# A change to a kernel

A Trainium2 kernel in raw Bass. Each change is traced through the code before it is run; then its result is given, and at the end why.

## The inputs

The reference program's inputs, by name, type and shape:

~~~text
x: float32 [8, 100, 256]
ctx_2048: float32 [8, 1444, 256]
mask_1xSxS2_ff0: float32 [1, 100, 1444]
g_xattn: float32 [2]
g_ffn: float32 [2]
L0_xattn_Wq: float32 [256, 2048]
L0_xattn_bq: float32 [2048]
L0_xattn_Wk: float32 [256, 512]
L0_xattn_bk: float32 [512]
L0_xattn_Wv: float32 [256, 512]
L0_xattn_bv: float32 [512]
L0_xattn_Wo: float32 [2048, 256]
L0_xattn_qn_w: float32 [128]
L0_xattn_kn_w: float32 [128]
L0_ffn_gate_weight: float32 [8, 256]
L0_ffn_wi: float32 [8, 256, 1024]
L0_ffn_wo: float32 [8, 1024, 256]
L1_xattn_Wq: float32 [256, 256]
L1_xattn_bq: float32 [256]
L1_xattn_Wkv: float32 [256, 512]
L1_xattn_bkv: float32 [512]
L1_xattn_Wp: float32 [256, 256]
L1_xattn_bp: float32 [256]
L1_ffn_Wr: float32 [8, 256]
L1_ffn_Wg: float32 [8, 176, 256]
L1_ffn_Wu: float32 [8, 176, 256]
L1_ffn_Wd: float32 [8, 256, 176]
L1_ffn_Wsg: float32 [352, 256]
L1_ffn_Wsu: float32 [352, 256]
L1_ffn_Wsd: float32 [256, 352]
~~~

## The kernel

This version passes the check below. Parts that the changes do not touch are left out, as marked.

~~~python
from contextlib import ExitStack
import itertools
import numpy as np
import concourse.bass as bass
from concourse import mybir
F32 = mybir.dt.float32
BF16 = mybir.dt.bfloat16
I16 = mybir.dt.int16
I32 = mybir.dt.int32
ALU = mybir.AluOpType
ACT = mybir.ActivationFunctionType
AX = mybir.AxisListType
P = 128
BANK = 512
B = 8
S = 100
T = B * S
NT = -(-T // P)
TR = T - (NT - 1) * P
SE = 1444
D = 256
DC = D // P
# ... lines 23 to 25 left out
ROUND = 12582912.0
class Space:
    def __init__(self, nc, ctx, stage):
        self.nc, self.ctx, self.stage, self.sems = nc, ctx, stage, []
        ctx.callback(self.release)
    def release(self):
        if self.sems:
            self.nc.clear_and_free_semaphores(self.sems)
            self.nc.all_engine_barrier()
    def sb(self, name, shape, dt=F32):
        return self.ctx.enter_context(self.nc.sbuf_tensor(f"{self.stage}_{name}", shape, dt))
    def ps(self, name, shape, dt=F32):
        return self.ctx.enter_context(self.nc.psum_tensor(f"{self.stage}_{name}", shape, dt))
    def sem(self, name):
        self.sems.append(self.nc.alloc_semaphore(f"{self.stage}_{name}"))
        return self.sems[-1]
class Chain:
    def __init__(self, eng, sem, base=0):
        self.eng, self.sem, self.base, self.n = eng, sem, base, 0
    def __call__(self, ins):
        self.n += 1
        ins.then_inc(self.sem, 1)
        self.eng.wait_ge(self.sem, self.base + self.n)
# ... lines 49 to 56 left out
        sp = Space(nc, ctx, "const")
        zeroed, made = sp.sem("zeroed"), sp.sem("made")
        block = ctx.enter_context(nc.Block())
        @block.gpsimd
        def _(pool):
            pool.memset(ident[:, :], 0.0).then_inc(zeroed, 1)
            pool.wait_ge(zeroed, 1)
            pool.affine_select(out=ident[:, :], in_=ident[:, :], compare_op=ALU.not_equal, fill=1.0, base=0,
                               pattern=[[-1, P]], channel_multiplier=1).then_inc(made, 1)
            pool.memset(ones[:, :], 1.0).then_inc(made, 1)
def layer_norm(nc, stage, ident, xres, xnT, xrow=None, x_src=None, g_src=None, gates=None, add_src=None, gate=None):
# ... lines 68 to 70 left out
        sp = Space(nc, ctx, stage)
        y = xrow if xrow is not None else sp.sb("y", [P, NT, D])
        junk = sp.sb("junk", [P, 2, D])
        add = sp.sb("add", [P, NT, D]) if add_src is not None else None
# ... lines 75 to 78 left out
        (g_in, cleared, summed, dve_own, mean_done, squared, var_done, sqrted, normed, turned, evac) = (sp.sem(n) for n in names)
        x_in = [sp.sem(f"x_in{i}") for i in range(3)]
        block = ctx.enter_context(nc.Block())
# ... lines 82 to 143 left out
        def _(pe):
            for j, (h, c) in enumerate(TURNS):
                for n in range(*HALVES[h]):
                    rows = P if n < NT - 1 else TR
                    at = (n - 4 * h) * P
                    if c == 0:
                        pe.wait_ge(normed, n + 1)
                    mm = pe.transpose(xt[j][:, at:at + rows], y[0:rows, n, c * P:(c + 1) * P],
                                      ident[0:rows, 0:rows])
                mm.then_inc(turned, 1)
NH, NKV, HD = 16, 4, 128
KC = -(-SE // P)
KR = SE - (KC - 1) * P
SOFT = float(HD) ** -0.5
def attention0(nc, ident, ones, xnT, ctxT, maskT, Wq, bq, Wk, bkT, Wv, bvT, Wo, qn_w, kn_w, out):
# ... lines 159 to 166 left out
    ORDER = (1, 2, 0)
    rows_of = lambda c: P if c < KC - 1 else KR
    rows_in = lambda n: P if n < NT - 1 else TR
    with ExitStack() as ctx:
        sp = Space(nc, ctx, "a0")
# ... lines 172 to 180 left out
        cx = sp.sb("cx", [P, 2, DC, SE])
# ... lines 182 to 191 left out
        wq = big[:, 0:4096].rearrange("p (c n) -> p c n", c=DC)
# ... lines 193 to 195 left out
        qst = sp.sb("qst", [P, 3, NH])
# ... lines 197 to 206 left out
        psum = sp.ps("banks", [P, 8, BANK])
# ... lines 208 to 220 left out
        block = ctx.enter_context(nc.Block())
# ... lines 222 to 407 left out
        def _(dve):
# ... lines 409 to 481 left out
            def subtract(s):
# ... lines 483 to 527 left out
        def _(act):
# ... lines 529 to 570 left out
            def deviations(s):
# ... lines 572 to 575 left out
                act.activation(ksd[0:KR, KC - 1:KC], MB[0:KR, KC - 1:KC], ACT.Sqrt, bias=eps[0:KR, :],
                               scale=1.0 / HD).then_inc(k_sd, 1)
# ... lines 578 to 632 left out
def moe0(nc, ident, ones, xres, gate_col, xnT, xrow, gateT, wi, wo):
    HC = I0 // P
    W4 = 4 * CAP
    NS = 4
    with ExitStack() as ctx:
        sp = Space(nc, ctx, "m0")
        gw = sp.sb("gw", [P, DC, E0])
        before = sp.sb("before", [P, P])
# ... lines 641 to 652 left out
        psum = sp.ps("banks", [P, 8, BANK])
# ... lines 654 to 660 left out
        w_in = [sp.sem(f"w_in{j}") for j in range(NS)]
        block = ctx.enter_context(nc.Block())
# ... lines 663 to 665 left out
        def _(pool):
            pool.memset(before[:, :], 1.0).then_inc(pool_own, 1)
            pool.iota(slot_no[:, :], [[1, CAP]], 0, 0, allow_small_or_imprecise_dtypes=True).then_inc(set_up, 1)
            pool.iota(index_weight[:, :, :], [[0, NT], [-1, E0]], E0, 0,
                      allow_small_or_imprecise_dtypes=True).then_inc(set_up, 1)
            pool.memset(gate[:, 0], 0.0).then_inc(set_up, 1)
            pool.wait_ge(pool_own, 1)
            pool.affine_select(out=before[:, :], in_=before[:, :], compare_op=ALU.is_gt, fill=0.0, base=0,
                               pattern=[[1, P]], channel_multiplier=-1).then_inc(set_up, 1)
        @block.sync
        def _(sync):
            sync.dma_start(gw[:, :, :], gateT.rearrange("(c p) e -> p c e", p=P)).then_inc(loaded, 16)
            for i in range(0, E0 // NS):
                for j in range(NS):
                    sync.wait_ge(e_ready, NS * i + j + 1)
                    sync.dma_start(wi_t[:, j, :, :],
                                   wi[NS * i + j].rearrange("(c p) n -> p c n", p=P)).then_inc(w_in[j], 16)
                    sync.dma_start(wo_t[:, j, :, :],
                                   wo[NS * i + j].rearrange("(c p) n -> p c n", p=P)).then_inc(w_in[j], 16)
        @block.vector
        def _(dve):
# ... lines 687 to 733 left out
        def _(act):
# ... lines 735 to 745 left out
        def _(pe):
# ... lines 747 to 813 left out
NROUT = E1 * F1 // P
NCH1 = -(-(E1 * F1 + FS1) // P)
TH = T // 2
def moe1(nc, ident, xres, gate_col, xnT, WrT, Wgu, Wd, out):
    ORDER = list(range(NROUT, NCH1)) + list(range(NROUT))
# ... lines 819 to 823 left out
    rows_of = lambda n: P if n < NT - 1 else TR
    with ExitStack() as ctx:
        sp = Space(nc, ctx, "m1")
# ... lines 827 to 841 left out
        psum = sp.ps("banks", [P, 8, BANK])
# ... lines 843 to 850 left out
        block = ctx.enter_context(nc.Block())
        @block.gpsimd
        def _(pool):
# ... lines 854 to 869 left out
        def _(sync):
            sync.dma_start(gw[:, :, :], WrT.rearrange("(c p) e -> p c e", p=P)).then_inc(loaded, 16)
            for c in ORDER:
                sync.dma_start(wgu[:, c], Wgu[c]).then_inc(wgu_in[c], 16)
            sync.dma_start(wd[:, :, :], Wd.rearrange("c p d -> p c d")).then_inc(wd_in, 16)
            for n in range(NT):
                sync.wait_ge(o_done, n + 1)
                sync.dma_start(out[n * P:n * P + rows_of(n), :], res[0:rows_of(n), n, :]).then_inc(stored, 16)
            sync.wait_ge(stored, 16 * NT)
        @block.scalar
        def _(act):
# ... lines 881 to 894 left out
        def _(dve):
# ... lines 896 to 907 left out
            for i, (c, half) in enumerate(STEPS):
                to = gu[:, c, half * TH:(half + 1) * TH]
# ... lines 910 to 923 left out
        def _(pe):
# ... lines 925 to 967 left out
H1, HD1 = 16, 16
F16 = mybir.dt.float16
U8 = mybir.dt.uint8
NR = 4
RK = B * SE // NR
CH = 2 * -(-RK // (2 * P))
CR = (RK - (CH - 2) * P) // 2
# ... lines 975 to 1035 stand in the diff
                if r:
                    sync.wait_ge(cx_used, NM * (r - 1) + m + 1)
                at = m * BANK
# ... lines 1039 to 1151 stand in the diff
            mm.then_inc(vt_ready, 1)
            pe.wait_ge(vd_done, 1)
            for k in range(DC):
                mm = pe.matmul(xps[:, 1, k * P:(k + 1) * P], ones[:, :], vdiag[:, k, :], start=True, stop=True)
# ... lines 1156 to 1187 stand in the diff
                act.copy(vint[:, j % 2].rearrange("p h c d -> p c h d"),
                         vi[:, j % 2].rearrange("p c (h d) -> p c h d", h=H1)).then_inc(v_done, 1)
        @block.vector
        def _(dve):
            own = Chain(dve, own_)
# ... lines 1193 to 1226 stand in the diff
                    dve.wait_ge(split, t - 1)
                dve.tensor_tensor(by_head(kh), by_head(kq), scale(1), ALU.mult).then_inc(khat_done, 1)
                if t and t % 3 == 0:
                    magnitudes(t - 1)
            magnitudes(NU - 1)
# ... lines 1232 to 1349 stand in the diff
    UW = (3 * BANK, RK - 3 * BANK)
    UAT = (0, 3 * BANK)
    NU = 2 * NR
    VLAG = 2 * NU + 2
# ... lines 1354 to 1368 left out
    with ExitStack() as ctx:
        sp = Space(nc, ctx, "a1")
        kb = sp.sb("kb", [P, 2, RK], F16)
        vb = sp.sb("vb", [P, 2, NR * CH, HD1], BF16)
        qb = sp.sb("qb", [P, 2, NR, T], F16)
# ... lines 1374 to 1383 stand in the diff
        pt = sp.sb("pt", [P, NR, NB, 2, P], BF16)
        mx = sp.sb("mx", [P, 2, NU])
        nb = sp.sb("nb", [P, 2])
        sums = sp.sb("sums", [P, 3, QT1, NR])
        osc = sp.sb("osc", [P, 2, QT1])
        ao = sp.sb("ao", [P, NT, C])
        wp = sp.sb("wp", [P, DC, D])
        aoT = sc[:, 0, 0:DC * T].rearrange("p (c t) -> p c t", c=DC)
# ... lines 1392 to 1403 stand in the diff
        pt_in = [sp.sem(f"pt_in{g}") for g in range(NR)]
        block = ctx.enter_context(nc.Block())
        rng = lambda g: slice(32 * g, 32 * g + 32)
        def from_one(eng, sem, value):
            if value > 0:
                eng.wait_ge(sem, value)
        @block.sync
# ... lines 1411 to 1417 stand in the diff
                    sync.dma_start(qb[rng(g), par, g, :], q_dram[h]).then_inc(kv_in[par], 16)
                sync.dma_start(vb[:, par].rearrange("p c d -> p (c d)"),
                               v_dram[h].rearrange("p c d -> p (c d)")).then_inc(kv_in[par], 16)
# ... lines 1421 to 1427 stand in the diff
                    sync.wait_ge(pv_done, NR * left_at[lt - 1] + g + 1)
                sync.dma_start(vl[:, :, g * CH:(g + 1) * CH, :].rearrange("p h c d -> p h (c d)"),
                               v_dram[4 * lt:4 * lt + 4, :, g * CH:(g + 1) * CH, :].rearrange("h p c d -> p h (c d)")
                               ).then_inc(vl_in, 16)
            def turn(t, g):
                wait_apart(sync, exp_done, NR * t + g + 1, passed)
                if t:
                    wait_apart(sync, conv_done, NR * (t - 1) + g + 1, passed)
                sync.dma_start_transpose(pp[:, g], pi[:, g, :].bitcast(I16)).then_inc(pt_in[g], 16)
            left_loads = {}
            for lt in range(NLEFT):
                begin = left_at[lt - 1] + 4 if lt else 2
# ... lines 1440 to 1452 stand in the diff
            sync.wait_ge(set_up, 1)
            for t in range(NTILE):
                for g in range(NR):
                    turn(t, g)
                kind, h, qt = order[t]
                if kind == "main" and qt == 1 and h + 1 < H1:
                    if t >= 2:
                        wait_apart(sync, pv_done, NR * (t - 1), passed)
                    head(h + 1)
                if t in left_loads:
                    load, lt, g = left_loads[t]
                    load(lt, g)
        @block.gpsimd
        def _(pool):
            pool.memset(qb[:, 1], 0.0).then_inc(q_cleared[1], 1)
            pool.memset(pi[:, :, RK:], 0).then_inc(set_up, 1)
            for t in range(NTILE):
                for g in range(NR):
                    wait_apart(pool, pt_in[g], 16 * (t + 1), passed)
                    if t:
                        wait_apart(pool, pv_done, NR * (t - 1) + g + 1, passed)
                    pool.tensor_scalar(pt[:, g], pp[:, g].bitcast(U8).rearrange("p b (q s) -> p b s q", s=2),
                                       1.0, 0.0, ALU.mult, ALU.add).then_inc(conv_done, 1)
        @block.scalar
        def _(act):
            for t in range(NTILE):
                j = group_at[t]
                act.wait_ge(bias_done, t + 1)
                if j >= 3:
                    act.wait_ge(o_own, 2 * j - 5)
                for g in range(NR):
                    if t:
                        wait_apart(act, pt_in[g], 16 * t, passed)
                    act.activation(pi[:, g, 0:RK], sc[:, (NR * t + g) % NPAIR, :], ACT.Exp,
                                   bias=nb[:, t % 2:t % 2 + 1], scale=1.0,
                                   accum_out=sums[:, j % 3, order[t][2], g:g + 1]).then_inc(exp_done, 1)
# ... lines 1489 to 1497 stand in the diff
            def bias(t):
                dve.wait_ge(max_found, t + 1)
                if t >= 2:
                    dve.wait_ge(exp_done, NR * (t - 1))
                dve.tensor_scalar(nb[:, t % 2:t % 2 + 1], top[:, t % 2:t % 2 + 1], -1.0, LN255,
                                  ALU.mult, ALU.add).then_inc(bias_done, 1)
            def sum_up(j):
                dve.tensor_reduce(osc[:, 0, 0:groups[j][3]], sums[:, j % 3, 0:groups[j][3], :], AX.X, ALU.add).then_inc(o_own, 1)
# ... lines 1506 to 1508 left out
            def outputs(j):
                kind, h, first, count = groups[j]
# ... lines 1511 to 1565 left out
        def _(pe):
# ... lines 1567 to 1596 left out
            def weigh(what, tile, u):
                values, to = what
# ... lines 1599 to 1650 left out
                                   start=(c == 0), stop=(c == DC - 1))
                mm.then_inc(res_ready, 1)
def build_program(nc, a, out):
    def dram(name, shape, dt=F32):
# ... lines 1655 to 1664 stand in the diff
        constants(nc, ident, ones)
        xres, gates = sp.sb("xres", [P, NT, D]), sp.sb("gates", [P, 4])
        g_src = [a[n][0:1, i:i + 1] for i in range(2) for n in ("g_xattn", "g_ffn")]
        layer_norm(nc, "ln0", ident, xres, xnT, x_src=a["x"], g_src=g_src, gates=gates)
        attention0(nc, ident, ones, xnT, a["ctxT"], a["maskT"], a["Wq0"], a["bq0"], a["Wk0"], a["bk0T"], a["Wv0"],
                   a["bv0T"], a["Wo0"], a["qn_w"], a["kn_w"], add0.rearrange("(b s) d -> b s d", b=B))
        with nc.sbuf_tensor("all_xrow", [P, NT, D], F32) as xrow:
# ... lines 1672 to 1680 stand in the diff
    row = lambda v: v.reshape(1, -1)
    col = lambda v: v.reshape(-1, 1)
    pad = np.zeros((NCH1 * P - E1 * F1 - FS1, D), np.float32)
    rows = lambda routed, shared: np.concatenate([routed.reshape(E1 * F1, D), shared, pad]).reshape(NCH1, P, D)
# ... lines 1685 to 1711 left out
~~~

## The check

Each version is built for the chip and then run in the instruction-level simulator with its race detector on. The run must end, and the outputs must be finite and agree with the reference within bounds. A version can fail by a data race, a semaphore race, a deadlock, NaN or inf, wrong values, a read of memory that it has not written, or a refusal by the build. The simulator fills memory that was never written with NaN and refuses most reads of bytes that still belong to an earlier tile. The race detector takes semaphore waits and drains, with what follows from them, as order. Queue order serves between TensorE's matmuls and transposes, except in the row-tile case below; on another engine it does not order a compute instruction's write after an earlier compute instruction's read, whatever the distance. It also counts as data races, when nothing orders them, two engines on one PSUM bank and 32-partition quadrant, reads included; two matmuls from different row tiles of one tiling mode into one bank and quadrant; and two Pool instructions in which different Q7 cores both read or both write the same 16 partitions, the cores being counted from each operand's start partition. A wait on an engine's compute instruction covers its earlier compute instructions. Most reads of SBUF or PSUM bytes last written under another tensor's name are refused, padding included.

## Change 1, to the kernel above

~~~diff
--- before.py
+++ after.py
@@ -975,61 +975,78 @@
 NM = -(-RK // BANK)
 LW = RK - (NM - 1) * BANK
 LN255 = float(np.log(255.0))
+QSCALE = float(HD1) ** -0.5
 QT1 = T // P
 NMAIN = H1 * QT1
 NLEFT = H1 // 4
 NTILE = NMAIN + NLEFT
-def kv1(nc, ident, ones, ctxT, Wkv, bkv, k_dram, v_dram, sv_dram):
+def kvq1(nc, ident, ones, xres, gate_col, bp, xnT, Wq, bq, ctxT, Wkv, bkv, sq, svc, q_dram, k_dram, v_dram):
     NPAIR = CH // 2
     NU = NR * NPAIR
     assert NPAIR == 2 * NM
     rows_in = lambda t: P if t % NPAIR < NPAIR - 1 else CR
-    def keys_of(u, c):
-        at = 2 * u * P
-        return slice(at + c * P, at + (c + 1) * P) if u < NPAIR - 1 else slice(at + c, RK, 2)
+    keys_in = lambda t: (2, P) if t % NPAIR < NPAIR - 1 else (1, 2 * CR)
+    def key_block(u, c):
+        at = 2 * u * P + c * P
+        return slice(at, min(at + P, RK))
+    def value_block(u, c):
+        return slice(2 * u * P + c, min(2 * (u + 1) * P, RK), 2)
     C = H1 * HD1
-    NPIECE, ON_POOL = 8, (6, 7)
+    NPIECE = 8
     PC = NR * CH // NPIECE
-    ORDER = (0, 1, 6, 2, 3, 4, 7, 5)
+    NS = 4
     with ExitStack() as ctx:
         sp = Space(nc, ctx, "kv")
         w = sp.sb("w", [P, DC, 2 * C])
         bias = sp.sb("bias", [P, 2 * C])
-        brest = sp.sb("brest", [P, 2, C])
-        bsplit = sp.sb("bsplit", [P, C], BF16)
+        brest = sp.sb("brest", [P, 2, 2 * C])
+        bsplit = sp.sb("bsplit", [P, 2 * C], BF16)
+        wq = sp.sb("wq", [P, DC, C])
+        qbias = sp.sb("qbias", [P, C])
+        bpb = sp.sb("bpb", [P, D])
         ones16 = sp.sb("ones16", [P, P], BF16)
         cx = sp.sb("ctx", [P, DC, RK])
         vrow = sp.sb("vrow", [P, NR * CH, C])
-        vraw = sp.sb("vraw", [P, 2, 2, C])
         vi = sp.sb("vi", [P, 2, PC, C], I16)
-        vint = sp.sb("vint", [P, 4, H1, PC, HD1], BF16)
+        vint = sp.sb("vint", [P, 2, H1, PC, HD1], BF16)
         ki = sp.sb("ki", [P, 2, 2 * C], I16)
         kst = sp.sb("kst", [P, 2, 3, 2 * H1])
         khat = sp.sb("khat", [P, 2, 2 * C])
-        ksplit = sp.sb("ksplit", [P, 2, 2, H1, 2, HD1], F16)
-        kT = sp.sb("kT", [P, 2, 4, BANK], F16)
+        ksplit = sp.sb("ksplit", [P, NS, 4, 2, 4, 2, HD1], F16)
+        kT = sp.sb("kT", [P, NS, 4, 2 * P], F16)
         vabs = sp.sb("vabs", [P, 2, C])
-        vcol = sp.sb("vcol", [P, DC, 3])
+        vcol = sp.sb("vcol", [P, DC, 2])
+        later = vrow[:, 3 * CH:4 * CH, :].rearrange("p c n -> p (c n)")
+        q = later[:, 0:NT * C].rearrange("p (n c) -> p n c", n=NT)
+        qst = later[:, 1792:1792 + 3 * NT * H1].rearrange("p (i n h) -> p i n h", i=3, n=NT)
+        qi = later[:, 2200:2200 + NT * C // 2].bitcast(I16).rearrange("p (n c) -> p n c", n=NT)
+        qrep = later[:, 3100:3100 + NT * C].bitcast(F16).rearrange("p (n h s d) -> p n h s d", n=NT, h=H1, s=2)
+        qT = sp.sb("qT", [P, NT, 4, P], F16)
         vdiag = sp.sb("vdiag", [P, DC, P])
         vsc = sp.sb("vsc", [P, C])
-        id16 = sp.sb("id16", [P, P], F16)
-        kps = sp.ps("kp", [P, 2, 2, C])
-        vps = sp.ps("vp", [P, 2, 2, C])
-        tps = sp.ps("tp", [P, 2, 2, 4, P], F16)
+        kps = sp.ps("kp", [P, 3, 2, C])
+        vps = sp.ps("vp", [P, 3, 2, C])
         xps = sp.ps("xp", [P, 2, BANK])
-        names = ("w_in", "cx_used", "k_ready", "v_ready", "k_read", "v_evac", "v_added", "own", "khat_done",
-                 "hi_done", "split", "turned", "t_evac", "vm_ready", "vt_ready", "vd_done", "vs_ready", "vsc_done", "stored",
-                 "id_done", "v_cleared", "b_split", "vi_done", "vp_done", "vp_round", "v_done", "sv_done", "passed")
-        (w_in, cx_used, k_ready, v_ready, k_read, v_evac, v_added, own_, khat_done,
-         hi_done, split, turned, t_evac, vm_ready, vt_ready, vd_done, vs_ready, vsc_done, stored,
-         id_done, v_cleared, b_split, vi_done, vp_done, vp_round, v_done, sv_done, passed) = (sp.sem(n) for n in names)
+        names = ("w_in", "cx_used", "k_ready", "v_ready", "k_read", "v_evac", "own", "khat_done",
+                 "hi_done", "split", "vm_ready", "vt_ready", "vd_done", "vs_ready", "vsc_done",
+                 "v_cleared", "b_split", "vi_done", "v_done",
+                 "wq_in", "bp_in", "bp_own", "q_cleared", "q_ready", "q_evac", "q_scaled", "q_int", "q_rep", "q_turned", "q_stored")
+        (w_in, cx_used, k_ready, v_ready, k_read, v_evac, own_, khat_done,
+         hi_done, split, vm_ready, vt_ready, vd_done, vs_ready, vsc_done,
+         v_cleared, b_split, vi_done, v_done,
+         wq_in, bp_in, bp_own, q_cleared, q_ready, q_evac, q_scaled, q_int, q_rep, q_turned, q_stored) = (sp.sem(n) for n in names)
         cx_in = [sp.sem(f"cx_in{m}") for m in range(NM)]
-        stored_k = [sp.sem(f"stored_k{i}") for i in range(2)]
+        turned = [sp.sem(f"turned{i}") for i in range(NS)]
+        stored_k = [sp.sem(f"stored_k{i}") for i in range(NS)]
         stored_v = [sp.sem(f"stored_v{i}") for i in range(2)]
         block = ctx.enter_context(nc.Block())
         width = [BANK] * (NM - 1) + [LW]
+        q_rows = lambda n: P if n < NT - 1 else TR
+        q_out = [kps[:, n // 2, n % 2, :] for n in range(NT - 1)] + [vps[:, 0, 0, :]]
         @block.sync
         def _(sync):
+            sync.dma_start(wq[:, :, :], Wq.rearrange("(c p) n -> p c n", p=P)).then_inc(wq_in, 16)
+            sync.dma_start(qbias[:, :], bq.to_broadcast([P, C])).then_inc(wq_in, 16)
             sync.dma_start(bias[:, :], bkv.to_broadcast([P, 2 * C])).then_inc(w_in, 16)
             sync.dma_start(w[:, :, :], Wkv.rearrange("(c p) n -> p c n", p=P)).then_inc(w_in, 16)
             def load(r, m):
@@ -1039,113 +1056,118 @@
                 sync.dma_start(cx[:, :, at:at + width[m]],
                                ctxT[:, :, r * RK + at:r * RK + at + width[m]].rearrange("c p n -> p c n")
                                ).then_inc(cx_in[m], 16)
-            def store(r, m):
-                sync.wait_ge(t_evac, NPAIR * r + 2 * (m + 1))
+            def turn(t):
+                sync.wait_ge(split, t + 1)
+                if t >= NS:
+                    sync.wait_ge(stored_k[t % NS], 16 * (t // NS))
+                sync.dma_start_transpose(kT[:, t % NS].rearrange("p q (c n) -> p (q c) n", c=2),
+                                         ksplit[:, t % NS].rearrange("p q c h s d -> p (q c h s d)")
+                                         ).then_inc(turned[t % NS], 16)
+            def store(t):
+                r, u = divmod(t, NPAIR)
+                count, n = keys_in(t)
+                sync.wait_ge(turned[t % NS], 16 * (t // NS + 1))
+                sync.dma_start(k_dram[:, r, :, 2 * u * P:2 * u * P + count * n].rearrange("q p n -> p q n"),
+                               kT[:, t % NS, :, 0:count * n]).then_inc(stored_k[t % NS], 16)
+            def queries():
+                sync.wait_ge(q_scaled, 1)
                 for i in range(4):
-                    dst = k_dram.rearrange("(q i) (g r) n -> i g r q n", i=4, g=NR)
-                    dst = dst[i, r, :, :, m * BANK:m * BANK + width[m]]
-                    sync.dma_start(dst, kT[32 * i:32 * i + 32, m % 2, :, 0:width[m]]).then_inc(stored_k[m % 2], 16)
+                    sync.dma_start(sq[32 * i:32 * i + 32, NMAIN:NTILE],
+                                   qst[0:TR, 1, NT - 1, :].rearrange("t (l i) -> i t l", i=4)[i],
+                                   allow_slow_non_contiguous=True).then_inc(q_stored, 16)
+                sync.wait_ge(q_rep, NT)
+                sync.dma_start_transpose(qT[:, :, :, :].rearrange("p n q t -> p (n q) t"),
+                                         qrep.rearrange("p n h s d -> p (n h s d)")).then_inc(q_turned, 16)
+                sync.wait_ge(q_turned, 16)
+                for q4 in range(4):
+                    to = q_dram[4 * q4:4 * q4 + 4].rearrange("h p t -> (h p) t")
+                    sync.dma_start(to[:, 0:(NT - 1) * P].rearrange("p (n t) -> p n t", t=P), qT[:, 0:NT - 1, q4, :]
+                                   ).then_inc(q_stored, 16)
+                    sync.dma_start(to[:, (NT - 1) * P:T], qT[:, NT - 1, q4, 0:TR]).then_inc(q_stored, 16)
             for m in range(NM):
                 load(0, m)
-            for r in range(0, NR - 1):
-                for m in range(NM):
-                    store(r, m)
-                    load(r + 1, m)
-            for m in range(NM):
-                store(NR - 1, m)
-            sync.wait_ge(sv_done, 1)
-            sync.dma_start(sv_dram.rearrange("(c p) a -> p c a", p=P), vcol[:, :, 1:2],
-                           allow_slow_non_contiguous=True).then_inc(stored, 16)
-            for j in ORDER:
-                if j in ON_POOL:
-                    slot = 2 + ON_POOL.index(j)
-                    sync.wait_ge(vp_round, slot - 1)
-                else:
-                    slot = j % 2
-                    sync.wait_ge(v_done, j + 1)
+            sync.dma_start(bpb[:, :], bp.to_broadcast([P, D])).then_inc(bp_in, 16)
+            queries()
+            for t in range(NU):
+                r, u = divmod(t, NPAIR)
+                if u % 2 == 1 and r + 1 < NR:
+                    load(r + 1, u // 2)
+                turn(t)
+                if t >= 2:
+                    store(t - 2)
+            store(NU - 2)
+            store(NU - 1)
+            for j in range(NPIECE):
+                sync.wait_ge(v_done, j + 1)
                 at = slice(j * PC, (j + 1) * PC)
                 sync.dma_start(v_dram[:, :, at, :].rearrange("h p c d -> p h (c d)"),
-                               vint[:, slot].rearrange("p h c d -> p h (c d)")
-                               ).then_inc(stored if j in ON_POOL else stored_v[slot], 16)
-            sync.wait_ge(stored, 16 * (1 + len(ON_POOL)))
+                               vint[:, j % 2].rearrange("p h c d -> p h (c d)")).then_inc(stored_v[j % 2], 16)
+            sync.wait_ge(q_stored, 16 * 12)
             for i in range(2):
-                sync.wait_ge(stored_v[i], 16 * (NPIECE - len(ON_POOL)) // 2)
-            for i in range(2):
-                sync.wait_ge(stored_k[i], 16 * 4 * NR * NM // 2)
+                sync.wait_ge(stored_v[i], 16 * NPIECE // 2)
+            for i in range(NS):
+                sync.wait_ge(stored_k[i], 16 * NU // NS)
         @block.gpsimd
         def _(pool):
-            pool.tensor_copy(id16[:, :], ident[:, :]).then_inc(id_done, 1)
-            for r in range(NR):
+            pool.memset(q[:, NT - 1, :], 0.0).then_inc(q_cleared, 1)
+            for r in range(NR - 1):
                 i = pool.memset(vrow[:, (r + 1) * CH - 2:(r + 1) * CH, :], 0.0)
             i.then_inc(v_cleared, 1)
-            pool.wait_ge(w_in, 32)
-            pool.wait_ge(v_cleared, 1)
+            pool.wait_ge(bp_in, 16)
+            pool.tensor_scalar(bpb[:, :], bpb[:, :], gate_col, None, ALU.mult).then_inc(bp_own, 1)
+            pool.wait_ge(bp_own, 1)
+            pool.tensor_tensor(xres[:, :, :], xres[:, :, :], bpb[:, :].unsqueeze(1).to_broadcast([P, NT, D]),
+                               ALU.add).then_inc(bp_own, 1)
+            pool.wait_ge(q_rep, NT)
+            pool.memset(vrow[:, NR * CH - 2:NR * CH, :], 0.0).then_inc(v_cleared, 1)
             def lower(t):
-                n = rows_in(t)
-                kh = khat[0:n, t % 2, :].rearrange("p (c h d) -> p c h d", c=2, h=H1)
+                count, n = keys_in(t)
+                kh = khat[0:n, t % 2, :].rearrange("p (c q h d) -> p c q h d", c=2, q=4, h=4)
                 pool.wait_ge(hi_done, t + 1)
-                for c in range(2):
-                    i = pool.tensor_tensor(ksplit[0:n, t % 2, c, :, 1, :], kh[:, c], ksplit[0:n, t % 2, c, :, 0, :],
+                for c in range(count):
+                    i = pool.tensor_tensor(ksplit[0:n, t % NS, :, c, :, 1, :], kh[:, c], ksplit[0:n, t % NS, :, c, :, 0, :],
                                            ALU.subtract)
                 i.then_inc(split, 1)
             for t in range(NU):
-                n, at = rows_in(t), t // NPAIR * CH + 2 * (t % NPAIR)
-                pool.wait_ge(v_evac, t + 1)
-                pool.tensor_tensor(vrow[0:n, at:at + 2, :], vraw[0:n, t % 2, :, :],
-                                   bias[0:n, C:2 * C].unsqueeze(1).to_broadcast([n, 2, C]), ALU.add).then_inc(v_added, 1)
-                if t:
-                    lower(t - 1)
-            lower(NU - 1)
-            pool.wait_ge(vsc_done, 1)
-            for n, j in enumerate(ON_POOL):
-                v = vrow[:, j * PC:(j + 1) * PC, :]
-                pool.tensor_tensor(v, v, vsc[:, :].unsqueeze(1).to_broadcast([P, PC, C]), ALU.mult).then_inc(vp_done, 1)
-                pool.wait_ge(vp_done, n + 1)
-                pool.tensor_scalar(vint[:, 2 + n].rearrange("p h c d -> p c h d"),
-                                   v.rearrange("p c (h d) -> p c h d", h=H1), ROUND, ROUND, ALU.add,
-                                   ALU.subtract).then_inc(vp_round, 1)
+                lower(t)
         @block.tensor
         def _(pe):
+            pe.wait_ge(wq_in, 32)
+            for n in range(NT):
+                for k in range(DC):
+                    mm = pe.matmul(q_out[n][0:q_rows(n), :], xnT[:, k, n * P:n * P + q_rows(n)], wq[:, k, :],
+                                   start=(k == 0), stop=(k == DC - 1))
+                mm.then_inc(q_ready, 1)
             pe.wait_ge(w_in, 32)
-            pe.wait_ge(id_done, 1)
             pe.wait_ge(b_split, 1)
-            def turn(t):
-                n = rows_in(t)
-                pe.wait_ge(split, t + 1)
-                if t >= 2:
-                    pe.wait_ge(t_evac, t - 1)
-                for c in range(2):
-                    for q in range(4):
-                        mm = pe.transpose(tps[:, t % 2, c, q, 0:n],
-                                          ksplit[0:n, t % 2, c, 4 * q:4 * q + 4].rearrange("p h s d -> p (h s d)"),
-                                          id16[0:n, 0:n])
-                mm.then_inc(turned, 1)
             for t in range(NU):
                 r, u = divmod(t, NPAIR)
                 n = rows_in(t)
+                count, nk = keys_in(t)
                 if u % 2 == 0:
                     pe.wait_ge(cx_in[u // 2], 16 * (r + 1))
-                if t >= 2:
-                    pe.wait_ge(k_read, t - 1)
-                for c in range(2):
-                    pe.matmul(kps[0:n, t % 2, c, :], ones16[:, 0:n], bsplit[:, :], start=True, stop=False)
+                if t >= 3:
+                    pe.wait_ge(k_read, t - 2)
+                else:
+                    pe.wait_ge(q_evac, 2 * t + 2)
+                for c in range(count):
+                    pe.matmul(kps[0:nk, t % 3, c, :], ones16[:, 0:nk], bsplit[:, 0:C], start=True, stop=False)
                     for k in range(DC):
-                        mm = pe.matmul(kps[0:n, t % 2, c, :], cx[:, k, keys_of(u, c)], w[:, k, 0:C],
+                        mm = pe.matmul(kps[0:nk, t % 3, c, :], cx[:, k, key_block(u, c)], w[:, k, 0:C],
                                        start=False, stop=(k == DC - 1))
                 mm.then_inc(k_ready, 1)
-                if t >= 2:
-                    pe.wait_ge(v_evac, t - 1)
+                if t >= 3:
+                    pe.wait_ge(v_evac, t - 2)
+                elif t == 0:
+                    pe.wait_ge(q_evac, NT)
                 for c in range(2):
+                    pe.matmul(vps[0:n, t % 3, c, :], ones16[:, 0:n], bsplit[:, C:2 * C], start=True, stop=False)
                     for k in range(DC):
-                        mm = pe.matmul(vps[0:n, t % 2, c, :], cx[:, k, keys_of(u, c)], w[:, k, C:2 * C],
-                                       start=(k == 0), stop=(k == DC - 1))
+                        mm = pe.matmul(vps[0:n, t % 3, c, :], cx[:, k, value_block(u, c)], w[:, k, C:2 * C],
+                                       start=False, stop=(k == DC - 1))
                 mm.then_inc(v_ready, 1)
                 if u % 2 == 1:
                     pe.nop().then_inc(cx_used, 1)
-                if t >= 2:
-                    turn(t - 2)
-            turn(NU - 2)
-            turn(NU - 1)
             pe.wait_ge(vm_ready, 1)
             for k in range(DC):
                 mm = pe.transpose(xps[:, 0, k * P:(k + 1) * P], vabs[:, 0, k * P:(k + 1) * P], ident[:, :])
@@ -1156,32 +1178,28 @@
             mm.then_inc(vs_ready, 1)
         @block.scalar
         def _(act):
-            def out_of_psum(t):
-                n, u = rows_in(t), t % NPAIR
-                m = u // 2
-                used = NM // 2 * (t // NPAIR) + m // 2
-                if u % 2 == 0 and used:
-                    act.wait_ge(stored_k[m % 2], 16 * 4 * used)
-                act.wait_ge(turned, t + 1)
-                at = (u % 2) * 2 * P
-                act.copy(kT[:, m % 2, :, at:at + 2 * n].rearrange("p q (n c) -> p c q n", c=2),
-                         tps[:, t % 2, :, :, 0:n]).then_inc(t_evac, 1)
+            act.wait_ge(q_int, 1)
+            for n in range(NT):
+                act.copy(qrep[:, n], qi[:, n, :].rearrange("p (h d) -> p h d", h=H1).unsqueeze(2).to_broadcast([P, H1, 2, HD1])
+                         ).then_inc(q_rep, 1)
             for t in range(NU):
-                n = rows_in(t)
+                n, at = rows_in(t), t // NPAIR * CH + 2 * (t % NPAIR)
+                count, nk = keys_in(t)
                 act.wait_ge(v_ready, t + 1)
-                if t >= 2:
-                    act.wait_ge(v_added, t - 1)
-                act.copy(vraw[0:n, t % 2, :, :], vps[0:n, t % 2, :, :]).then_inc(v_evac, 1)
+                if t % NPAIR == NPAIR - 1:
+                    act.wait_ge(v_cleared, 1 if t < NU - 1 else 2)
+                if t == 3 * NPAIR:
+                    act.wait_ge(q_turned, 16)
+                    act.wait_ge(q_stored, 16 * 12)
+                act.copy(vrow[0:n, at:at + 2, :], vps[0:n, t % 3, :, :]).then_inc(v_evac, 1)
                 act.wait_ge(khat_done, t + 1)
-                if t >= 2:
-                    act.wait_ge(turned, t - 1)
-                act.copy(ksplit[0:n, t % 2, :, :, 0, :].rearrange("p c h d -> p (c h) d"),
-                         khat[0:n, t % 2, :].rearrange("p (g d) -> p g d", d=HD1)).then_inc(hi_done, 1)
-                if t >= 2:
-                    out_of_psum(t - 2)
-            out_of_psum(NU - 2)
-            out_of_psum(NU - 1)
-            for j in range(NPIECE - len(ON_POOL)):
+                if t >= NS:
+                    act.wait_ge(turned[t % NS], 16 * (t // NS))
+                for c in range(count):
+                    i = act.copy(ksplit[0:nk, t % NS, :, c, :, 0, :],
+                                 khat[0:nk, t % 2, c * C:(c + 1) * C].rearrange("p (q h d) -> p q h d", q=4, h=4))
+                i.then_inc(hi_done, 1)
+            for j in range(NPIECE):
                 act.wait_ge(vi_done, j + 1)
                 if j >= 2:
                     act.wait_ge(stored_v[j % 2], 16 * (j // 2))
@@ -1193,34 +1211,52 @@
             own(dve.memset(ones16[:, :], 1.0))
             own(dve.memset(bsplit[:, :], 0.0))
             own(dve.memset(vabs[:, 0, :], 0.0))
+            dve.wait_ge(q_cleared, 1)
+            dve.wait_ge(wq_in, 32)
+            for n in range(NT):
+                dve.wait_ge(q_ready, n + 1)
+                dve.tensor_tensor(q[0:q_rows(n), n, :], q_out[n][0:q_rows(n), :], qbias[0:q_rows(n), :],
+                                  ALU.add).then_inc(q_evac, 1)
             dve.wait_ge(w_in, 32)
-            own(dve.tensor_copy(bsplit[0:1, :], bias[0:1, 0:C]))
+            own(dve.tensor_copy(bsplit[0:1, :], bias[0:1, :]))
             for i, p in ((1, 32), (2, 64)):
-                own(dve.tensor_copy(bsplit[p:p + 1, :], bias[p:p + 1, 0:C]))
-                own(dve.tensor_tensor(brest[p:p + 1, 0, :], bias[p:p + 1, 0:C], bsplit[p:p + 1, :], ALU.subtract))
+                own(dve.tensor_copy(bsplit[p:p + 1, :], bias[p:p + 1, :]))
+                own(dve.tensor_tensor(brest[p:p + 1, 0, :], bias[p:p + 1, :], bsplit[p:p + 1, :], ALU.subtract))
                 own(dve.tensor_copy(bsplit[p:p + 1, :], brest[p:p + 1, 0, :]))
                 if i == 2:
                     own(dve.tensor_tensor(brest[p:p + 1, 1, :], brest[p:p + 1, 0, :], bsplit[p:p + 1, :], ALU.subtract))
                     own(dve.tensor_copy(bsplit[p:p + 1, :], brest[p:p + 1, 1, :]))
             dve.nop().then_inc(b_split, 1)
+            qh = q.rearrange("p n (h d) -> p n h d", h=H1)
+            dve.wait_ge(q_evac, NT)
+            own(dve.tensor_reduce(qst[:, 0], qh, AX.X, ALU.max, apply_absolute_value=True))
+            own(dve.tensor_scalar(qst[:, 1], qst[:, 0], QSCALE / 127.0, 1e-8, ALU.mult, ALU.max))
+            dve.nop().then_inc(q_scaled, 1)
+            own(dve.reciprocal(qst[:, 2], qst[:, 1]))
+            own(dve.tensor_scalar(qst[:, 2], qst[:, 2], QSCALE, None, ALU.mult))
+            dve.tensor_copy(sq[:, 0:NMAIN].rearrange("p (h n) -> p n h", h=H1), qst[:, 1, 0:QT1])
+            dve.tensor_tensor(qi.rearrange("p n (h d) -> p n h d", h=H1), qh,
+                              qst[:, 2].unsqueeze(3).to_broadcast([P, NT, H1, HD1]), ALU.mult).then_inc(q_int, 1)
             by_head = lambda ap: ap.rearrange("p (h d) -> p h d", d=HD1)
             def magnitudes(t):
                 j = t // 3
                 at = t // NPAIR * CH + 2 * (t % NPAIR)
-                dve.wait_ge(v_added, t + 1)
-                dve.wait_ge(v_cleared, 1)
+                dve.wait_ge(v_evac, t + 1)
+                if t % NPAIR == NPAIR - 1:
+                    dve.wait_ge(v_cleared, 1 if t < NU - 1 else 2)
                 own(dve.tensor_reduce(vabs[:, 1, :], vrow[:, at - 4:at + 2, :].rearrange("p c d -> p d c"), AX.X,
                                       ALU.max, apply_absolute_value=True))
                 own(dve.tensor_tensor(vabs[:, 0, :], vabs[:, 0, :], vabs[:, 1, :], ALU.max))
             for t in range(NU):
-                n, b = rows_in(t), t % 2
-                st, kh, kq = kst[0:n, b], khat[0:n, b, :], ki[0:n, b, :]
-                kp = kps[0:n, b].rearrange("p c n -> p (c n)")
-                scale = lambda i: st[:, i, :].unsqueeze(2).to_broadcast([n, 2 * H1, HD1])
+                (count, n), b = keys_in(t), t % 2
+                H = count * H1
+                st, kh, kq = kst[0:n, b], khat[0:n, b, 0:count * C], ki[0:n, b, 0:count * C]
+                kp = kps[0:n, t % 3, 0:count, :].rearrange("p c n -> p (c n)")
+                scale = lambda i: st[:, i, 0:H].unsqueeze(2).to_broadcast([n, H, HD1])
                 dve.wait_ge(k_ready, t + 1)
-                own(dve.tensor_reduce(st[:, 0, :], by_head(kp), AX.X, ALU.max, apply_absolute_value=True))
-                own(dve.tensor_scalar(st[:, 1, :], st[:, 0, :], 1.0 / 127.0, 1e-8, ALU.mult, ALU.max))
-                own(dve.reciprocal(st[:, 2, :], st[:, 1, :]))
+                own(dve.tensor_reduce(st[:, 0, 0:H], by_head(kp), AX.X, ALU.max, apply_absolute_value=True))
+                own(dve.tensor_scalar(st[:, 1, 0:H], st[:, 0, 0:H], 1.0 / 127.0, 1e-8, ALU.mult, ALU.max))
+                own(dve.reciprocal(st[:, 2, 0:H], st[:, 1, 0:H]))
                 dve.tensor_tensor(by_head(kq), by_head(kp), scale(2), ALU.mult).then_inc(k_read, 1)
                 dve.wait_ge(k_read, t + 1)
                 if t >= 2:
@@ -1232,118 +1268,20 @@
             dve.nop().then_inc(vm_ready, 1)
             dve.wait_ge(vt_ready, 1)
             own(dve.tensor_reduce(vcol[:, :, 0], xps[:, 0, 0:C].rearrange("p (k n) -> p k n", k=DC), AX.X, ALU.max))
-            own(dve.tensor_scalar(vcol[:, :, 1], vcol[:, :, 0], 1.0 / 127.0, 1e-8, ALU.mult, ALU.max))
-            dve.nop().then_inc(sv_done, 1)
-            own(dve.reciprocal(vcol[:, :, 2], vcol[:, :, 1]))
+            own(dve.tensor_scalar(svc[:, :], vcol[:, :, 0], 1.0 / 127.0, 1e-8, ALU.mult, ALU.max))
+            own(dve.reciprocal(vcol[:, :, 1], svc[:, :]))
             for k in range(DC):
-                own(dve.tensor_scalar(vdiag[:, k, :], ident[:, :], vcol[:, k, 2:3], None, ALU.mult))
+                own(dve.tensor_scalar(vdiag[:, k, :], ident[:, :], vcol[:, k, 1:2], None, ALU.mult))
             dve.nop().then_inc(vd_done, 1)
             dve.wait_ge(vs_ready, 1)
             dve.tensor_copy(vsc[:, :], xps[:, 1, 0:C]).then_inc(vsc_done, 1)
             dve.wait_ge(vsc_done, 1)
-            for j in range(NPIECE - len(ON_POOL)):
+            for j in range(NPIECE):
                 if j >= 2:
                     dve.wait_ge(v_done, j - 1)
                 dve.tensor_tensor(vi[:, j % 2], vrow[:, j * PC:(j + 1) * PC, :],
                                   vsc[:, :].unsqueeze(1).to_broadcast([P, PC, C]), ALU.mult).then_inc(vi_done, 1)
-def q1(nc, ident, xres, gate_col, bp, xnT, Wq, bq, q_dram, nsq_dram, nsql_dram):
-    C = H1 * HD1
-    scale = float(HD1) ** -0.5
-    with ExitStack() as ctx:
-        sp = Space(nc, ctx, "q1")
-        w = sp.sb("w", [P, DC, C])
-        bias = sp.sb("bias", [P, C])
-        q = sp.sb("q", [P, NT, C])
-        st = sp.sb("st", [P, 4, NT, H1])
-        nsq_t = sp.sb("nsq_t", [P, H1, QT1])
-        qrep = sp.sb("qrep", [P, NT, H1, 2, HD1], F16)
-        qT = sp.sb("qT", [P, 2, T], F16)
-        id16 = sp.sb("id16", [P, P], F16)
-        bpb = sp.sb("bpb", [P, D])
-        psum = sp.ps("qp", [P, 4, BANK])
-        tps = [sp.ps(f"tp{i}", [P, T], F16) for i in range(2)]
-        names = ("w_in", "q_ready", "own", "rep", "turned", "t_evac", "stored", "id_done", "nsq", "bp_in", "bp_own")
-        (w_in, q_ready, own_, rep, turned, t_evac, stored, id_done, nsq, bp_in, bp_own) = (
-            sp.sem(n) for n in names)
-        stored_q = [sp.sem(f"stored_q{i}") for i in range(2)]
-        block = ctx.enter_context(nc.Block())
-        rows_of = lambda n: P if n < NT - 1 else TR
-        @block.sync
-        def _(sync):
-            sync.dma_start(w[:, :, :], Wq.rearrange("(c p) n -> p c n", p=P)).then_inc(w_in, 16)
-            sync.dma_start(bias[:, :], bq.to_broadcast([P, C])).then_inc(w_in, 16)
-            sync.dma_start(bpb[:, :], bp.to_broadcast([P, D])).then_inc(bp_in, 16)
-            sync.wait_ge(nsq, 1)
-            sync.dma_start(nsq_dram, nsq_t[:, :, :].rearrange("p h n -> p (h n)")).then_inc(stored, 16)
-            sync.dma_start(nsql_dram, st[0:TR, 3, NT - 1, :]).then_inc(stored, 16)
-            for q4 in range(H1 // 4):
-                sync.wait_ge(t_evac, q4 + 1)
-                sync.dma_start(q_dram[4 * q4:4 * q4 + 4].rearrange("h p t -> (h p) t"),
-                               qT[:, q4 % 2, :]).then_inc(stored_q[q4 % 2], 16)
-            sync.wait_ge(stored, 32)
-            for i in range(2):
-                sync.wait_ge(stored_q[i], 16 * H1 // 8)
-        @block.gpsimd
-        def _(pool):
-            pool.tensor_copy(id16[:, :], ident[:, :]).then_inc(id_done, 1)
-            pool.memset(q[:, NT - 1, :], 0.0).then_inc(id_done, 1)
-            pool.wait_ge(bp_in, 16)
-            pool.tensor_scalar(bpb[:, :], bpb[:, :], gate_col, None, ALU.mult).then_inc(bp_own, 1)
-            pool.wait_ge(bp_own, 1)
-            pool.tensor_tensor(xres[:, :, :], xres[:, :, :], bpb[:, :].unsqueeze(1).to_broadcast([P, NT, D]), ALU.add)
-        @block.tensor
-        def _(pe):
-            pe.wait_ge(w_in, 32)
-            for n in range(NT):
-                rows = rows_of(n)
-                for k in range(DC):
-                    mm = pe.matmul(psum[0:rows, n // 2, (n % 2) * C:(n % 2 + 1) * C], xnT[:, k, n * P:n * P + rows],
-                                   w[:, k, :], start=(k == 0), stop=(k == DC - 1))
-                mm.then_inc(q_ready, 1)
-            pe.wait_ge(rep, 1)
-            pe.wait_ge(id_done, 2)
-            for q4 in range(H1 // 4):
-                if q4 >= 2:
-                    pe.wait_ge(t_evac, q4 - 1)
-                for n in range(NT):
-                    rows = rows_of(n)
-                    mm = pe.transpose(tps[q4 % 2][:, n * P:n * P + rows],
-                                      qrep[0:rows, n, 4 * q4:4 * q4 + 4].rearrange("p h s d -> p (h s d)"),
-                                      id16[0:rows, 0:rows])
-                mm.then_inc(turned, 1)
-        @block.scalar
-        def _(act):
-            for q4 in range(H1 // 4):
-                act.wait_ge(turned, q4 + 1)
-                if q4 >= 2:
-                    act.wait_ge(stored_q[q4 % 2], 16 * (q4 // 2))
-                act.copy(qT[:, q4 % 2, :], tps[q4 % 2][:, :]).then_inc(t_evac, 1)
-        @block.vector
-        def _(dve):
-            own = Chain(dve, own_)
-            dve.wait_ge(w_in, 32)
-            dve.wait_ge(id_done, 2)
-            for n in range(NT):
-                rows = rows_of(n)
-                if n % 2 == 0:
-                    dve.wait_ge(q_ready, min(n + 2, NT))
-                own(dve.tensor_tensor(q[0:rows, n, :], psum[0:rows, n // 2, (n % 2) * C:(n % 2 + 1) * C],
-                                      bias[0:rows, :], ALU.add))
-            qh = q[:, :, :].rearrange("p n (h d) -> p n h d", h=H1)
-            own(dve.tensor_scalar(q[:, :, :], q[:, :, :], scale, None, ALU.mult))
-            own(dve.tensor_reduce(st[:, 0], qh, AX.X, ALU.max, apply_absolute_value=True))
-            own(dve.tensor_scalar(st[:, 1], st[:, 0], 1.0 / 127.0, 1e-8, ALU.mult, ALU.max))
-            own(dve.reciprocal(st[:, 2], st[:, 1]))
-            own(dve.tensor_scalar(st[:, 3], st[:, 1], -1.0, None, ALU.mult))
-            dve.tensor_copy(nsq_t[:, :, :].rearrange("p h n -> p n h"), st[:, 3, 0:QT1]).then_inc(nsq, 1)
-            own(dve.tensor_tensor(qh, qh, st[:, 2].unsqueeze(3).to_broadcast([P, NT, H1, HD1]), ALU.mult))
-            own(dve.tensor_scalar(q[:, :, :], q[:, :, :], ROUND, ROUND, ALU.add, ALU.subtract))
-            for n in range(NT):
-                i = dve.tensor_copy(qrep[:, n], qh[:, n].unsqueeze(2).to_broadcast([P, H1, 2, HD1]))
-                own(i)
-            dve.nop().then_inc(rep, 1)
-            dve.nop().then_inc(own_, 1)
-def attention1(nc, ident, q_dram, nsq_dram, nsql_dram, k_dram, v_dram, sv_dram, Wp, xres, gate_col):
+def attention1(nc, ident, q_dram, k_dram, v_dram, sq, svc, Wp, xres, gate_col):
     C = H1 * HD1
     NPAIR = 6
     NB = CH // 2
@@ -1374,10 +1312,7 @@
         kl = sp.sb("kl", [P, 4, RK], F16)
         vl = sp.sb("vl", [P, 4, NR * CH, HD1], BF16)
         ql = sp.sb("ql", [P, H1, TR], F16)
-        nsq = sp.sb("nsq", [P, NTILE])
-        sq = sp.sb("sq", [P, NTILE])
         top = sp.sb("top", [P, 2])
-        svc = sp.sb("svc", [P, DC])
         sc = sp.sb("sc", [P, NPAIR, RK])
         pi = sp.sb("pi", [P, NR, NB * 2 * P], U8)
         pp = sp.sb("pp", [P, NR, NB, P], I16)
@@ -1392,12 +1327,12 @@
         psum = sp.ps("banks", [P, 8, BANK])
         flat = psum[:, :, :].rearrange("p b n -> p (b n)")
         OB = (6, 7)
-        names = ("nsq_in", "w_in", "kv_in0", "kv_in1", "vl_in", "a_ready", "a_done", "dve_ready", "bias_done", "exp_done",
+        names = ("w_in", "kv_in0", "kv_in1", "vl_in", "a_ready", "a_done", "bias_done", "exp_done",
                  "conv_done", "pv_done", "o_own", "o_evac", "set_up", "aot_ready", "aot_evac",
                  "res_ready", "res_done", "passed", "q_cleared0", "q_cleared1", "max_found")
-        (nsq_in, w_in, kv_in0, kv_in1, vl_in, a_ready, a_done, dve_ready, bias_done, exp_done, conv_done, pv_done, o_own, o_evac,
+        (w_in, kv_in0, kv_in1, vl_in, a_ready, a_done, bias_done, exp_done, conv_done, pv_done, o_own, o_evac,
          set_up, aot_ready, aot_evac, res_ready, res_done, passed, q_cleared0, q_cleared1, max_found) = (sp.sem(n) for n in names)
-        N_WEIGHTS, N_HEAD = 2 + NR, 16 * (2 + NR)
+        N_WEIGHTS, N_HEAD = 1 + NR, 16 * (1 + 2 * NR)
         kv_in = (kv_in0, kv_in1)
         q_cleared = (q_cleared0, q_cleared1)
         kl_in = [sp.sem(f"kl_in{g}") for g in range(NR)]
@@ -1411,7 +1346,8 @@
         def _(sync):
             def head(h):
                 par = h % 2
-                sync.dma_start(kb[:, par, :], k_dram[h]).then_inc(kv_in[par], 16)
+                for g in range(NR):
+                    sync.dma_start(kb[rng(g), par, :], k_dram[h // 4, g, rng(h % 4), :]).then_inc(kv_in[par], 16)
                 if h < 2:
                     sync.wait_ge(q_cleared[par], 1)
                 for g in range(NR):
@@ -1421,7 +1357,7 @@
             def left_keys(lt, g):
                 if lt:
                     sync.wait_ge(a_done, NU * left_at[lt - 1] + 2 * g + 2)
-                sync.dma_start(kl[rng(g), :, :], k_dram[4 * lt:4 * lt + 4, rng(g), :].rearrange("h p n -> p h n")
+                sync.dma_start(kl[rng(g), :, :], k_dram[lt, g].rearrange("(i r) n -> r i n", i=4)
                                ).then_inc(kl_in[g], 16)
             def left_values(lt, g):
                 if lt:
@@ -1440,13 +1376,6 @@
                 for n in range(2 * NR):
                     left_loads[begin + 2 * n] = (left_keys if n % 2 == 0 else left_values, lt, n // 2)
             head(0)
-            sync.dma_start(nsq[:, 0:NMAIN], nsq_dram).then_inc(nsq_in, 16)
-            for i in range(4):
-                sync.dma_start(nsq[32 * i:32 * i + 32, NMAIN:NTILE],
-                               nsql_dram.rearrange("t (l i) -> i t l", i=4)[i],
-                               allow_slow_non_contiguous=True).then_inc(nsq_in, 16)
-            sync.dma_start(svc[:, :], sv_dram.rearrange("(c p) a -> p (c a)", p=P),
-                           allow_slow_non_contiguous=True).then_inc(w_in, 16)
             for g in range(NR):
                 sync.dma_start(ql[rng(g)], q_dram[:, :, QT1 * P:T].rearrange("h p t -> p h t")).then_inc(w_in, 16)
             sync.dma_start(wp[:, :, :], Wp.rearrange("(c p) n -> p c n", p=P)).then_inc(w_in, 16)
@@ -1489,9 +1418,6 @@
         @block.vector
         def _(dve):
             dve.memset(qb[:, 0], 0.0).then_inc(q_cleared[0], 1)
-            dve.wait_ge(nsq_in, 16 * 5)
-            dve.tensor_scalar(sq[:, :], nsq[:, :], -1.0, None, ALU.mult).then_inc(dve_ready, 1)
-            dve.wait_ge(dve_ready, 1)
             def largest(t):
                 dve.wait_ge(a_done, NU * (t + 1))
                 dve.tensor_reduce(top[:, t % 2:t % 2 + 1], mx[:, t % 2, :], AX.X, ALU.max).then_inc(max_found, 1)
@@ -1655,10 +1581,8 @@
         return nc.dram_tensor(name, shape, dt, kind="Internal").ap()
     add0 = dram("add_0", (T, D))
     q_dram = dram("q_int", (H1, 2 * HD1, T), F16)
-    nsq_dram, nsql_dram = dram("q_scale", (P, NMAIN)), dram("q_scale_last", (TR, H1))
-    k_dram = dram("k_split", (H1, P, RK), F16)
+    k_dram = dram("k_split", (H1 // 4, NR, P, RK), F16)
     v_dram = dram("v_int", (H1, P, NR * CH, HD1), BF16)
-    sv_dram = dram("v_scale", (H1 * HD1, 1))
     with ExitStack() as ctx:
         sp = Space(nc, ctx, "all")
         ident, ones, xnT = sp.sb("ident", [P, P]), sp.sb("ones", [P, P]), sp.sb("xnT", [P, DC, T])
@@ -1672,9 +1596,10 @@
             layer_norm(nc, "ln1", ident, xres, xnT, xrow, add_src=add0, gate=gates[:, 0:1])
             moe0(nc, ident, ones, xres, gates[:, 1:2], xnT, xrow, a["gateT0"], a["wi0"], a["wo0"])
         layer_norm(nc, "ln2", ident, xres, xnT)
-        kv1(nc, ident, ones, a["ctxT"], a["Wkv1"], a["bkv1"], k_dram, v_dram, sv_dram)
-        q1(nc, ident, xres, gates[:, 2:3], a["bp1"], xnT, a["Wq1"], a["bq1"], q_dram, nsq_dram, nsql_dram)
-        attention1(nc, ident, q_dram, nsq_dram, nsql_dram, k_dram, v_dram, sv_dram, a["Wp1"], xres, gates[:, 2:3])
+        with nc.sbuf_tensor("all_sq", [P, NTILE], F32) as sq, nc.sbuf_tensor("all_svc", [P, DC], F32) as svc:
+            kvq1(nc, ident, ones, xres, gates[:, 2:3], a["bp1"], xnT, a["Wq1"], a["bq1"], a["ctxT"], a["Wkv1"], a["bkv1"],
+                 sq, svc, q_dram, k_dram, v_dram)
+            attention1(nc, ident, q_dram, k_dram, v_dram, sq, svc, a["Wp1"], xres, gates[:, 2:3])
         layer_norm(nc, "ln3", ident, xres, xnT)
         moe1(nc, ident, xres, gates[:, 3:4], xnT, a["gateT1"], a["Wgu1"], a["Wd1"], out)
 def lay_out(i):
~~~

### Trace

1. The diff, in order.
- Constants: `QSCALE` is added.
- `kv1` and `q1` merge into `kvq1`. Keys are taken in contiguous blocks, values with stride 2.
- SBUF: `brest` and `bsplit` widen; `wq`, `qbias`, `bpb`, `qT` are new; `q`, `qst`, `qi`, `qrep` are views of `vrow`'s last quarter; `vraw` and `id16` go; `ksplit` and `kT` get 4 slots.
- PSUM: `kps` and `vps` have three slots each; `tps` goes; `q_out` borrows `kps` and `vps`.
- Sync: `turn` is a DMA transpose, with `store(t)`, `queries()`, `turned[4]` and `stored_k[4]`.
- Pool: `xres` update, clears, `lower`.
- PE: query matmuls first, then the value bias by matmul.
- ACT: `qrep`, direct copy into `vrow`. DVE: query evacuation and scaling.
- `attention1`: `sq` and `svc` come from outside, `N_WEIGHTS` and `N_HEAD` change, `k_dram` is `[4, NR, P, RK]`.

2. Sizes. RK = 2888, CH = 24, CR = 36, NM = 6, NPAIR = 12, NU = 48, NT = 7, TR = 32, C = 256, PC = 12. At u = 11, `key_block` gives 2816:2888, 72 keys, and `keys_in` gives (1, 72). `value_block` gives 36 for each c. Position 256u+2n+c holds that key in natural order and the value chunk 2u+c row n holds the same key, which suits the `(q s) -> s q` split of `pt`. The orders agree.

3. SBUF in `kvq1`, bytes per partition: w 4096, bias 2048, brest 4096, bsplit 1024, wq 2048, qbias 1024, bpb 1024, ones16 256, ctx 23104, vrow 98304, vi 12288, vint 12288, ki 2048, kst 768, khat 4096, ksplit 8192, kT 8192, vabs 2048, vcol 16, qT 7168, vdiag 1024, vsc 1024. The sum is 196176. Outside: ident 512, ones 512, xnT 6400, xres 7168, gates 16, sq 400, svc 8, together 15016. The total is 211192, under about 208 KiB (224 KiB less the 16 KiB scratch), and rounding to 32 adds under 100. PSUM: 3 + 3 + 2 banks = 8. Both fit.

4. Views in `later` (6144 words): q 0:1792, qst 1792:2128, qi 2200:3096, qrep 3100:4892, all disjoint. The late clear of `vrow[:, 94:96]` is words 5632:6144, outside them. ACT overwrites from t = 36. Are the old reads over? `act.wait_ge(q_turned, 16)` covers the transpose and, through `sync.wait_ge(q_rep, NT)`, ACT's own reads of `qi`. `q_stored` 16*12 matches 4 + 8 DMAs and covers `qst`. `q_int` covers DVE's reads, the `sq` copy included. Ordered.

5. `qrep` begins at byte 12400 of the quarter, which is 16 modulo 32. The Trainium skill's DMA page lists 32-byte SBUF alignment for the crossbar transpose; it does not say whether a source off that boundary is refused. The destination `qT` starts at a tile. This stays an uncertain risk of a refusal.

6. Query matmuls. Each `kps` slot is 2*256*4 = 2048 bytes, one whole bank. `q_out = [kps[:, n // 2, n % 2, :] ...]` puts n = 0 and n = 1 in bank 0 of `kps`, n = 2 and 3 in the next, n = 4 and 5 in the third. n = 6 is alone in `vps` slot 0.
PE runs `for n in range(NT)` with `mm.then_inc(q_ready, 1)` and no wait inside the loop. DVE runs `dve.wait_ge(q_ready, n + 1)` and then reads `q_out[n]`.
Trip n = 0: DVE starts at `q_ready` = 1 and reads bank 0, columns 0:256, on all 128 partitions. PE's n = 1 matmuls write bank 0, columns 256:512, on the same partitions, right after raising that count.
Does anything order them? PE has no wait on `q_evac` before the `t` loop, and DVE's wait for n = 0 asks only for 1. The removed `q1` had `if n % 2 == 0: dve.wait_ge(q_ready, min(n + 2, NT))`, which held the read until both halves of the bank were written; that wait went with the block.
The same pairing recurs for n = 2 against 3 and n = 4 against 5. The Trainium skill's PSUM page makes two engines on one bank and quadrant a collision even at disjoint columns. The stated check counts it as a data race.

7. Could earlier waits delay DVE past n = 1? `q_cleared` and `wq_in` precede DVE's loop, but neither follows a PE matmul of n = 1. No happens-before edge exists, whatever the timing.

8. Handover to the main loop: PE at t = 0, 1, 2 waits `q_evac` 2, 4, 6, matching the pairs of slots 0, 1, 2. `vps` slot 0 waits for 7. From t = 3, `k_read` t-2 and `v_evac` t-2 cover slot t-3. Closed.

9. `ksplit` and `kT` slots. At t = 4 ACT waits `turned[0]` 16, transpose 0 done. Pool's low half follows `hi_done`. `turn(4)` waits `stored_k[0]` 16. `store(4)` waits `turned[0]` 32. The finals are 16*48/4 = 192 = 12 stores each. At t = 11, slot 3 has unwritten rows only from this trip; t = 3 and 7 filled them all. `khat` is guarded by `split` t-1. All of these hold.

10. Deadlock? Sync at t = 1 loads (1, 0) after `cx_used` 1, which needs PE through t = 1; PE there needs only `q_evac` and `cx_in`. At a middle trip t = 25, `cx_used` 13 needs `k_read` 23 and `v_evac` 23, and so transposes no later than turn(18), issued already. At t = 47 no load remains. ACT's `v_cleared` 2 needs only `q_rep` 7 and Pool's bp steps before it. No cycle.

11. Transposes: the `turn` blocks are (q c) of 128 columns, 8 of them, and `qT` has 28 blocks; each matches its destination. All are on SP, one stream.

12. `attention1`: `head` issues 4 + 4 + 1 = 9 DMAs, and `N_HEAD` is 16*9. The weights are 4 + 1 = `N_WEIGHTS` 5. `k_dram[h // 4, g, rng(h % 4)]` matches the stored partition 32*(h%4)+r. `sq` columns 0:96 are head-major as before, and 96:100 keep the (l i) order. `svc` keeps its layout. Where `N_HEAD` is waited on is left out.

13. Weighing. The unordered PE write of n = 1 against the DVE read of n = 0 in one PSUM bank and its quadrants follows from printed lines on every schedule. The alignment at step 5 would come earlier, at build, but is only possible. The forecast is a data race on the first `kps` bank, between the query matmul and the bias add.

Verdict before the run: it fails with a data race (chance of passing: 4 in 100).

### Result

The version was refused by the build.

~~~text
AssertionError: Cannot rearrange SBTensorHandle or PSumTensorHandle across different partitions
  line 1600, in build_program: kvq1(nc, ident, ones, xres, gates[:, 2:3], a["bp1"], xnT, a["Wq1"], a["bq1"], a["ctxT"], a["Wkv1"], a["bkv1"],
  line 1046, in kvq1: @block.sync
  line 1090, in _: queries()
  line 1076, in queries: qst[0:TR, 1, NT - 1, :].rearrange("t (l i) -> i t l", i=4)[i],
~~~

## Trying a fix

The build refuses, at line 1076 inside `queries()`, the view `qst[0:TR, 1, NT - 1, :].rearrange("t (l i) -> i t l", i=4)[i]`. `qst` lies in SBUF through `vrow`, so `t` is the partition dimension, and this pattern puts `i` in front of it. The removed line used the same pattern on `nsql_dram`, a DRAM tensor, where that is allowed; the new source set the fault off. A repair must keep `t` first and still pick heads `4 * l + i`: `"t (l i) -> t i l"` with `[:, i, :]` gives the same 32 by 4 elements. No other printed SBUF view in `kvq1` moves its partition. Behind the refusal stands the separate race of step 6, so the `q_ready` wait is rounded up to the bank's pair as well.

~~~diff
--- before.py
+++ after.py
@@ -1074,5 +1074,5 @@
                 for i in range(4):
                     sync.dma_start(sq[32 * i:32 * i + 32, NMAIN:NTILE],
-                                   qst[0:TR, 1, NT - 1, :].rearrange("t (l i) -> i t l", i=4)[i],
+                                   qst[0:TR, 1, NT - 1, :].rearrange("t (l i) -> t i l", i=4)[:, i, :],
                                    allow_slow_non_contiguous=True).then_inc(q_stored, 16)
                 sync.wait_ge(q_rep, NT)
@@ -1215,5 +1215,5 @@
             dve.wait_ge(wq_in, 32)
             for n in range(NT):
-                dve.wait_ge(q_ready, n + 1)
+                dve.wait_ge(q_ready, min(n - n % 2 + 2, NT))
                 dve.tensor_tensor(q[0:q_rows(n), n, :], q_out[n][0:q_rows(n), :], qbias[0:q_rows(n), :],
                                   ALU.add).then_inc(q_evac, 1)
~~~

The new view keeps partitions 0:32 in front and reads the same elements, so the refusal should go. The waits become 2, 2, 4, 4, 6, 6, 7; PE raises all seven counts without waiting for `q_evac`, so no cycle arises, and each bank is read after both its halves are written. No space changes. The main remaining risk is the crossbar transpose of `qrep`, whose source starts 16 bytes off a 32-byte boundary, besides faults in left-out lines. Chance of passing: 62 in 100.

The patched version failed with a data race.

~~~text
RaceCondition: Single-core race (core 0)
WRITE(kv_ctx) without proper synchronization with prior op READ(kv_ctx) which is PE instruction #3060, but this WRITE is only synchronized with PE instructions through #3058. The current op is SDMA packets on HWDGE queue of SP (qSPDynamicHW) engines 0,1,2,3,4,5,6,7,8,9,10,11,12,13,14,15 (#79 on engine 0).
Prior Instruction I-9168 :  PE Matmult out=[dt.float32@kv_kp_set+512:[[1536, 128], [1, 256]]] in=[dt.float32@kv_w_set:[[1024, 128], [1, 256]], dt.float32@kv_ctx_set+256:[[5776, 128], [1, 128]]] start_tensor_calc=False stop_tensor_calc=False tile_size=(128, 128) tile_position=(0, 0) 
[cut]
~~~

### A second try, on top of the first

The first try's refusal is gone, and a fault that it hid now shows. The DMA that writes `kv_ctx` is ordered only after PE instruction #3058, while #3060, the key matmul of t = 1 (keys 256:384, output in `kps` slot 1), still reads there. `load(1, 0)` waits for `cx_used` 1, raised by `pe.nop()`; a nop shows dispatch, not completion of the matmuls before it. Formerly `store(r, m)` ran first, and its `t_evac` wait followed those reads. The change placed `load(r + 1, u // 2)` ahead of `turn(t)`, which left the nop alone. The wait can rest on a matmul's own count: the last reader of block m in round r - 1 raises `v_ready` to 2 * (NM * (r - 1) + m + 1). The printed DVE nops follow chained waits and stand.

~~~diff
--- before.py
+++ after.py
@@ -1052,5 +1052,5 @@
             def load(r, m):
                 if r:
-                    sync.wait_ge(cx_used, NM * (r - 1) + m + 1)
+                    sync.wait_ge(v_ready, 2 * (NM * (r - 1) + m + 1))
                 at = m * BANK
                 sync.dma_start(cx[:, :, at:at + width[m]],
~~~

For r = 1, m = 0 the wait is `v_ready` 2, raised by the last value matmul of t = 1, and it covers all earlier PE reads of that block. At odd t it is t + 1, which PE reaches with transposes up to t - 7 at most, already issued, so no cycle arises. No memory changes. The risk left is another fault further on, in `attention1` or in left-out lines. Chance of passing: 80 in 100.

The patched version passed the check.

The run confirms that all three edits together pass the check, though the patched version was not run on a chip. They cure the faults: the view is legal, and `load` waits for a count that a matmul raises. The rounded `q_ready` wait gives up the overlap of a bank's first bias add with its second matmul group, and no run tested it alone. `cx_used` is still raised, but in `kvq1` nothing printed waits for it.

## Why change 1 failed

A `rearrange` of a view of an `SBTensorHandle`, as `qst` is here, may not put another dimension before the partition, even where an index then removes it; the rule comes from the message. Before the change the source was `nsql_dram`, in DRAM, where no dimension is a partition. Of the hidden fault, the Trainium skill's PSUM page says that a nop's increment shows only that earlier instructions were dispatched. The `t_evac` wait, itself raised by finished work, had protected the reads.

On a chip. The build refuses this version, so no program exists and nothing reaches a chip.

The trace in hindsight. Step 4 took the four stores that read `qst` only as part of the 12 DMAs whose count lets ACT overwrite it, and step 12 checked only the column order of `sq`. Neither asked whether the view was legal on an SBUF source, although the diff shows the pattern removed from a DRAM source and added on `qst[0:TR, ...]`.

Step 13 ranked a race first although any build refusal precedes it, and the only refusal it weighed was the alignment of step 5. Both patched builds left `qrep` where it was and were accepted, so that suspicion did not come true.

The bank sharing of step 6 is real by the printed lines and the check's rule, but no run met it, since the first patch already changed that wait. Step 10 used `cx_used` only to look for a cycle. It did not ask whether `pe.nop().then_inc(cx_used, 1)` shows that the reads of `cx` have ended, nor which wait had done that before `store` moved. The byte total in step 3, 211192, recounts correctly.

To carry over. When a change moves a DMA source from DRAM into a view of an `SBTensorHandle`, recheck every `rearrange` on it: the partition axis must stay first in the pattern, even if a later index would remove the axis placed before it. When a change moves or removes a wait, look for counts raised by a nop that leaned on it.
